# A change to a kernel

A Trainium2 kernel in raw Bass. Each change is traced through the code before it is run; then its result is given, and at the end why.

## The inputs

From the reference program:

~~~python
kernel_name = 'mk_adj_preln_d4_adj_r2_645b92'
~~~

The reference program's inputs, by name, type and shape:

~~~text
x: float32 [64, 128, 128]
adj: float32 [64, 128, 128]
L0_gnn_pool_p: float32 [128]
L0_gnn_W_ih: float32 [384, 128]
L0_gnn_W_hh: float32 [384, 128]
L0_gnn_b_ih: float32 [384]
L0_gnn_b_hh: float32 [384]
L0_gnn_W0: float32 [1, 128, 128]
L1_gnn_W_ioux: float32 [256, 128]
L1_gnn_b_ioux: float32 [256]
L1_gnn_W_iouh: float32 [256, 128]
L1_gnn_b_iouh: float32 [256]
L1_gnn_W_coux: float32 [128, 128]
L1_gnn_b_coux: float32 [128]
L1_gnn_W_couh: float32 [128, 128]
L1_gnn_b_couh: float32 [128]
L2_gnn_eps: float32 [1]
L2_gnn_W1: float32 [128, 256]
L2_gnn_b1: float32 [256]
L2_gnn_W2: float32 [256, 128]
L2_gnn_b2: float32 [128]
L3_gnn_W_rel: float32 [128, 128]
L3_gnn_b_rel: float32 [128]
L3_gnn_W_root: float32 [128, 128]
L3_gnn_ln_gamma: float32 [128]
L3_gnn_ln_beta: float32 [128]
~~~

## The kernel

This version passes the check below. Parts that the changes do not touch are left out, as marked.

~~~python
from contextlib import ExitStack
import concourse.bass as bass
from concourse import mybir
F32 = mybir.dt.float32
BF16 = mybir.dt.bfloat16
ALU = mybir.AluOpType
ACT = mybir.ActivationFunctionType
AX_X = mybir.AxisListType.X
P = 128
UN = 4
BLK = 8
GB = P // BLK
PRO = 24
RING = 2 * UN
SB = 4
LAG = 3
BAND = BLK + LAG - 1
LN_EPS = 1e-5
def need(eng, sem, count):
    if isinstance(count, int) and count <= 0:
        return
    eng.wait_ge(sem, count)
# ... lines 23 to 41 left out
def at(tile, t):
    if isinstance(t, int):
        return tile[:, t, :]
    return tile[:, bass.ds(t, 1), :].rearrange("p a d -> p (a d)")
def rows(tensor, t):
    if isinstance(t, int):
        return tensor[t, :, :]
    return tensor[bass.ds(t, 1), :, :].rearrange("a n m -> n (a m)")
def graph_layers(nc, d, out):
    x, adj = d["x"], d["adj"]
    T, N, D = x.shape
    NBLK = N // BLK
    NG = T // GB
    assert N == P and D == P and T * BLK == 512
    at_scr = nc.dram_tensor("at_scr", (T, N, N), F32, kind="Internal").ap()
    an_scr = nc.dram_tensor("an_scr", (T, N, N), F32, kind="Internal").ap()
    c_scr = nc.dram_tensor("c_scr", (N * BAND, T), F32, kind="Internal").ap()
    h_scr = nc.dram_tensor("h_scr", (N, T, D), F32, kind="Internal").ap()
    with ExitStack() as ctx:
        def sb(name, shape):
            return ctx.enter_context(nc.sbuf_tensor(name, shape, F32))
        def sem(name):
            return ctx.enter_context(nc.semaphore(name))
        banks = [ctx.enter_context(nc.psum_tensor(f"bank{i}", [P, 512], F32)) for i in range(8)]
        ident = sb("ident", [P, P])
# ... lines 67 to 87 left out
        x_res = sb("x_res", [P, T, D])
        xh = sb("xh", [P, 2, N, T])
        h_t, xpb = xh[:, 0, :, :], xh[:, 1, :, :]
        far_cols = NG * NG * NG * SB * BLK
        bdiag = sb("bdiag", [P, (SB + 1) * SB // 2 * T * BLK + 3 * far_cols])
        RUN = [(SB - e) * BLK for e in range(SB)]
        bd_near, o = [], 0
        for run in RUN:
            bd_near.append(bdiag[:, o:o + T * run].rearrange("p (g b i) -> p g b i", g=NG, b=GB))
            o += T * run
        bd_far = bdiag[:, o:o + 3 * far_cols].rearrange("p (c g b i) -> p c g b i", c=3, g=GB, b=SB)
        near_cols = o
        first = sb("first", [P, 52 * T])
        adj_s = first[:, 0:UN * N].rearrange("p (u n) -> p u n", u=UN)
        an_s = first[:, UN * N:2 * UN * N].rearrange("p (u n) -> p u n", u=UN)
        h_a = first[:, 2 * UN * N:3 * UN * N].rearrange("p (u n) -> p u n", u=UN)
# ... lines 104 to 126 left out
        h_b = sb("h_b", [P, UN, D])
# ... lines 128 to 147 left out
        r_ps, z_ps, n_ps = sem("r_gate_sum"), sem("z_gate_sum"), sem("n_gate_sum")
        r_done, z_done, n_done = sem("r_ready"), sem("z_ready"), sem("n_ready")
        hn_done, pre_done, zo_done, m_done, w_ready, omz_done = (sem("hn_scaled"), sem("n_input_ready"), sem("zw_ready"),
                                                       sem("omz_n_ready"), sem("w_ready"), sem("omz_ready"))
        wt_ps, wn_sb = sem("w_new_turned"), sem("w_new_copied")
        out_ps, x1_done = sem("layer0_product"), sem("x1_ready")
        mask_done = sem("adjn_masked")
        cleared = sem("block_diagonals_cleared")
        stB, mvB, rsB0, rsB = sem("stats_b"), sem("mean_var_b"), sem("var_eps_b"), sem("rstd_b")
        nmB, hB = sem("mean_rstd_b"), sem("h_b_ready")
        ht_ps, ht_sb = sem("h_b_turned"), sem("h_t_ready")
        bR, bZ, bN, bAT, bSB, bXA, bW, bO = banks
        def ring(w):
            return slots1[:, w % UN, 2 + w // UN, :]
        W_IH, W_HH, W_0, W_IX, W_IH1, W_CX, W_CH = 0, 3, 6, 7, 9, 11, 12
        def alone(eng):
# ... lines 164 to 177 stand in the diff
        h8 = slots1[:, :, :, :]
        cnt_of = [BLK - 1 - k + (BLK if k >= BLK - LAG else 0) for k in range(BLK)]
        cf_first = [sum(cnt_of[:k]) for k in range(BLK + 1)]
        def cf(k, i):
            o = (cf_first[k] + i) * T
            return first[:, o:o + T]
        coef = early[0:T, 0:N * BAND]
        CHUNKS = N * BAND // P
        cf_turned = wide[:, 0:CHUNKS, :]
        def h32(s):
            tile = early[:, 0:GB * P] if s == 0 else xpb[:, (s - 1) * SB * BLK:s * SB * BLK, :].rearrange("p n b -> p (n b)")
            return tile.rearrange("p (g d) -> p g d", d=P)
        def wide_rows(n):
            return max(0, min(cnt_of[n % BLK], N - 1 - n) - 1)
        def mults(n):
            return sum(1 for i in range(n + 1) if wide_rows(i) > 0)
        def state_and_next(n):
            h_n = xh[:, 0, n, :]
# ... lines 196 to 202 stand in the diff
        s_ctp, s_cts, s_cst = sem("coef_turned"), sem("coef_copied"), sem("coef_stored")
# ... lines 204 to 222 stand in the diff
            return min(SB * (e // SB) + SB, NBLK - 1)
        def group_nodes(e):
            return max(0, e * BLK - LAG), min(N, (e + 1) * BLK - LAG)
        def far_nodes(s):
            return max(0, s * SB * BLK - LAG), (s + 1) * SB * BLK - LAG
        taken = [0]
        slot_space = bdiag[:, :]
        def slots(width=1):
            first = taken[0]
            taken[0] += UN * width
            return slot_space[:, first * P:taken[0] * P].rearrange("p (u n) -> p u n", u=UN)
        st3 = sb("st3", [P, 3, UN, 6])
        mv3 = sb("mv3", [P, 3, UN, 2])
        rs3 = sb("rs3", [P, 3, UN, 3])
        ae_in, ac_in, ae_s = slots(), slots(), slots()
        x2_s, h2_s, agg_s, hid_s = slots(), slots(), slots(), slots(2)
# ... lines 239 to 264 left out
        def _(sp):
            sp.dma_start(x_res[:, 0:PRO, :], x[0:PRO, :, :].rearrange("t n d -> n t d")).then_inc(s_xload[0], 16)
            loads = [0]
            def w(dst, src):
                sp.dma_start(dst, src).then_inc(s_wload, 16)
                loads[0] += 1
            for i, name in ((W_IH, "L0_gnn_W_ih"), (W_HH, "L0_gnn_W_hh"), (W_IX, "L1_gnn_W_ioux"),
                            (W_IH1, "L1_gnn_W_iouh"), (W_CX, "L1_gnn_W_coux"), (W_CH, "L1_gnn_W_couh")):
                c = d[name].shape[0] // P
# ... lines 274 to 277 left out
            for name in ("L0_gnn_b_ih", "L0_gnn_b_hh", "L1_gnn_b_ioux", "L1_gnn_b_iouh", "L1_gnn_b_coux",
                         "L1_gnn_b_couh", "L2_gnn_b1", "L3_gnn_ln_gamma", "L3_gnn_ln_beta"):
                c = d[name].shape[0] // P
# ... lines 281 to 289 left out
            def load_late():
                for dst, src in ((w1[:, :, :], d["L2_gnn_W1"].rearrange("p (c k) -> p c k", c=2)),
# ... lines 292 to 296 left out
                    sp.dma_start(dst, src).then_inc(s_wload3, 16)
            def load_adj(t, q, u, w):
# ... lines 299 to 301 left out
                src = rows(adj, t)
                sp.dma_start(adj_s[:, u, :], src).then_inc(adj_in[u], 16)
            def store_at(t, q, u, w):
                need(sp, at_sb, t + 1)
                dst = rows(at_scr, t)
                sp.dma_start(dst, pa_s[:, u, 1, :]).then_inc(at_out[u], 16)
            def store_adjn(t, q, u, w):
                need(sp, adjn_done, t + 1)
                dst = rows(an_scr, t)
                sp.dma_start(dst, an_s[:, u, :]).then_inc(s_anout[u], 16)
# ... lines 312 to 314 left out
            band = bass.AP(an_scr.tensor, 1, [[N * N, T], [N + 1, N - 1], [1, BAND]])
            sp.wait_ge(s_wt_sb, 5)
            sp.dma_start(coef[:, 0:(N - 1) * BAND].rearrange("b (n i) -> b n i", i=BAND), band).then_inc(s_cts, 16)
            def load_near(e):
                if e % SB == 0 and e > 0:
                    sp.wait_ge(s_acc, e)
                n0, n1 = group_nodes(e)
                run = (near_last(e) - e) * BLK
                for b in range(GB):
                    src = bass.AP(an_scr.tensor, b * NG * N * N + n0 * N + (e + 1) * BLK,
                                  [[N, n1 - n0], [N * N, NG], [1, run]])
                    sp.dma_start(bd_near[e % SB][b:(n1 - n0) * GB:GB, :, b, 0:run], src).then_inc(s_near[e % 2], 16)
            def load_coef_row(m, k):
                n = m * BLK + k
                rows_ = min(cnt_of[k], N - 1 - n)
                src = bass.AP(c_scr.tensor, n * BAND * T, [[0, P], [1, rows_ * T]])
                sp.dma_start(first[:, cf_first[k] * T:(cf_first[k] + rows_) * T], src).then_inc(s_cf[k], 16)
            def store_states(e, count):
                n0, n1 = group_nodes(e)
                sp.wait_ge(s_ta, count)
                sp.dma_start(h_scr[n0:n1, :, :].rearrange("k (b g) d -> (k b) (g d)", g=NG),
                             h8[0:(n1 - n0) * GB, e % SB, :, :].rearrange("p g d -> p (g d)")).then_inc(s_hscr, 16)
            sp.wait_ge(s_cts, 17)
# ... lines 338 to 346 left out
                sp.wait_ge(at_out[u], 16 * (T // UN))
            for m in range(NBLK):
                if 0 < m < NBLK - 1:
                    load_near(m)
                for k in range(BLK):
                    n = m * BLK + k
                    if m < NBLK - 1:
                        sp.wait_ge(s_p2, mults(n))
                        if (m + 1) * BLK + k < N - 1:
                            load_coef_row(m + 1, k)
                    if k == BLK - LAG:
                        store_states(m, m + 1)
                        if m in (SB - 1, 2 * SB - 1, 3 * SB - 1):
                            s = m // SB
                            n0, n1 = far_nodes(s)
# ... lines 362 to 370 stand in the diff
                src = rows(at_scr, t)
                sp.dma_start(ae_in[:, u, :], src).then_inc(in_ld[u], 16)
            def load_x(t, q, u, w):
                need(sp, q_x2, t - UN + 1)
                sp.dma_start(h_in[:, u, :], h_scr[:, t, :] if isinstance(t, int) else
                             h_scr[:, bass.ds(t, 1), :].rearrange("n a d -> n (a d)")).then_inc(in_ld[u], 16)
            def load_ac(t, q, u, w):
                need(sp, q_cvp, t - UN + 1)
                src = rows(at_scr, t)
                sp.dma_start(ac_in[:, u, :], src).then_inc(ac_ld[u], 16)
            def store_out(t, q, u, w):
                need(sp, q_o, t + 1)
                dst = rows(out, t)
                sp.dma_start(dst, o_s[:, u, :]).then_inc(o_st[u], 16)
            sp.wait_ge(s_hscr, 16 * (NBLK + 1))
            sp.wait_ge(s_job_read, len(JOBS))
            sp.wait_ge(s_acc, NBLK - 1)
# ... lines 388 to 391 left out
        def _(pool):
# ... lines 393 to 395 left out
            g.memset(ident[:, :], 0.0).then_inc(s_const, 1)
            g.memset(below[:, :], 1.0).then_inc(s_const, 1)
            pool.wait_ge(s_const, 4)
            g.affine_select(out=ident[:, :], in_=ident[:, :], compare_op=ALU.not_equal, fill=1.0, base=0,
# ... lines 400 to 425 left out
                    alone(pool)
                g.affine_select(out=ring(w), in_=an_s[:, u, :], compare_op=ALU.is_ge, fill=0.0, base=0,
                                pattern=[[-1, P]], channel_multiplier=1).then_inc(mask_done, 1)
            def one_minus_z(t, q, u, w):
                need(pool, m_done, t)
                need(pool, z_done, t + 1)
                if not isinstance(t, int):
                    alone(pool)
                g.tensor_scalar(omz_s[:, :], z_s[:, :], -1.0, 1.0, ALU.mult, ALU.add).then_inc(omz_done, 1)
            def gate_z(t, q, u, w):
                need(pool, w_ready, t + 1)
                g.tensor_tensor(zw_s[:, :], z_s[:, :], w_s[:, u % 2, :], ALU.mult).then_inc(zo_done, 1)
            pipeline(pool, T, [(8, one_minus_z), (8, gate_z), (2, rstd(mv_a, rsA0, mvA, rsA, rs_a)),
                               (11, rstd(mv_b, rsB0, mvB, rsB, rs_b, hB)), (7, mask_adj)])
            def load_far(s, window, done):
# ... lines 441 to 452 stand in the diff
            pool.wait_ge(s_job_read, 4)
            load_far(0, 3, s_far[0])
            pool.wait_ge(s_job_read, 8)
            load_far(1, 3, s_far[0])
            pool.wait_ge(s_job_read, 12)
            load_far(2, 3, s_far[1])
            pool.wait_ge(s_setp, 5)
            def adj_eps(t, q, u, w):
                need(pool, q_agp, t - UN + 1)
                need(pool, in_ld[u], 32 * (q + 1))
                g.tensor_tensor(ae_s[:, u, :], ae_in[:, u, :], eye_eps[:, :], ALU.add).then_inc(q_ae, 1)
            def x2b(t, q, u, w):
                need(pool, q_x2, t + 1)
                if not isinstance(t, int):
                    alone(pool)
# ... lines 468 to 472 left out
        def _(act):
            a = nc.scalar
            a.preload_act_table_set("sigmoid_and_others")
            for c in range(4):
                n = min(4, 13 - 4 * c)
                act.wait_ge(s_wt_ps, c + 1)
                a.activation(w_t[:, 4 * c:4 * c + n, :], banks[c][:, 0:n * P], ACT.Copy).then_inc(s_wt_sb, 1)
            a.activation(bcol[:, :], banks[3][:, P:P + 16], ACT.Copy).then_inc(s_wt_sb, 1)
            act.wait_ge(s_wt_sb, 5)
            a.activation(w_s[:, 0, :], w_t[:, W_0, :], ACT.Copy).then_inc(w_ready, 1)
            act.wait_ge(s_setp, 3)
            act.wait_ge(s_rpn, 1)
            def sig_r(t, q, u, w):
                need(act, r_ps, t + 1)
                need(act, hn_done, t)
                a.activation(r_s[:, :], bR[:, 0:P], ACT.Sigmoid, bias=bias[:, 0:1]).then_inc(r_done, 1)
            def sig_z(t, q, u, w):
                need(act, z_ps, t + 1)
                need(act, zo_done, t)
                a.activation(z_s[:, :], bZ[:, 0:P], ACT.Sigmoid,
# ... lines 493 to 497 left out
            def copy_at(t, q, u, w):
# ... lines 499 to 501 left out
                a.activation(pa_s[:, u, 1, :], bAT[:, 0:P], ACT.Copy).then_inc(at_sb, 1)
            def relu_a(t, q, u, w):
                need(act, xa_ps, t - UN + 1)
                need(act, nmA, q * 2 + u // 2 + 1)
                a.activation(h_a[:, u, :], at(x_res, t), ACT.Relu, bias=rs_a[:, u, 2:3],
                             scale=rs_a[:, u, 1:2]).then_inc(hA, 1)
            def tanh_score(t, q, u, w):
                need(act, pick_done, t - UN + 1)
                need(act, sc_done, t + 1)
                a.activation(th[:, u, :], score[:, u, :], ACT.Tanh, scale=rpn[:, 0:1]).then_inc(th_done, 1)
            def copy_xa(t, q, u, w):
                need(act, out_ps, t - UN + 1)
                need(act, xa_ps, t + 1)
                a.activation(xa_s[:, u, :], bXA[:, 0:2 * P], ACT.Copy).then_inc(xa_sb, 1)
            def copy_wn(t, q, u, w):
                need(act, out_ps, t - 1)
                need(act, wt_ps, t + 1)
                a.activation(wn_s[:, u % 2, :], bW[:, 0:P], ACT.Copy).then_inc(wn_sb, 1)
            def relu_b(t, q, u, w):
                need(act, ht_ps, t - UN + 1)
                need(act, nmB, q * 2 + u // 2 + 1)
                a.activation(h_b[:, u, :], at(x_res, t), ACT.Relu, bias=rs_b[:, u, 2:3],
                             scale=rs_b[:, u, 1:2]).then_inc(hB, 1)
            def copy_ht(t, q, u, w):
                need(act, wt_ps, min(t + 6, T) if isinstance(t, int) else t + 6)
                need(act, ht_ps, t + 1)
                if isinstance(t, int):
                    dst = xh[:, :, :, t:t + 1]
                else:
                    alone(act)
                    dst = xh[:, :, :, bass.ds(t, 1)]
                a.activation(dst, bW[:, P:3 * P].rearrange("p (c n a) -> p c n a", c=2, a=1),
                             ACT.Copy).then_inc(ht_sb, 1)
            pipeline(act, T, [(8, sig_r), (8, sig_z), (5, tanh_score), (8, tanh_n), (3, copy_at), (6, copy_xa),
                              (9, copy_wn), (4, relu_a), (13, relu_b), (14, copy_ht)])
            def gates(n):
                col = n % BLK * T
                need(act, s_rx, n)
                act.wait_ge(s_r2p, n + 1)
                a.activation(rg[:, :], bR[:, col:col + T], ACT.Sigmoid, bias=bias[:, 2:3]).then_inc(s_r2, 1)
                need(act, s_zx, n)
                act.wait_ge(s_z2p, n + 1)
# ... lines 544 to 550 stand in the diff
                need(act, s_hscr, 16 * (e - SB + 1))
                need(act, s_acc, SB * (e // SB) if e < NBLK else 0)
                act.wait_ge(s_tp, e + 1)
                a.activation(h8[0:(n1 - n0) * GB, e % SB, :, :], bank_tr[0:(n1 - n0) * GB, :].rearrange(
                    "p (g d) -> p g d", d=P), ACT.Copy).then_inc(s_ta, 1)
            for n in range(N):
                m, k = n // BLK, n % BLK
                gates(n)
                act.wait_ge(s_c2p, n + 1)
# ... lines 560 to 576 stand in the diff
                need(act, q_nm[0], q * 2 + u // 2 + 1)
                a.activation(h2_s[:, u, :], x2_s[:, u, :], ACT.Relu, bias=rs3[:, 0, u, 2:3],
                             scale=rs3[:, 0, u, 1:2]).then_inc(q_h2, 1)
            def copy_agg(t, q, u, w):
                need(act, q_hip, (t - UN + 1) // 2 if isinstance(t, int) else 2 * q + (u // 2) - 1)
                need(act, q_agp, t + 1)
                a.activation(agg_s[:, u, :], (banks[0], banks[7])[u % 2][:, 0:P], ACT.Copy).then_inc(q_ags, 1)
            def hidden(t, q, u, w):
                if u % 2 == 0:
                    return
                need(act, q_w2p, t - UN + 1)
                need(act, q_hip, q * 2 + u // 2 + 1)
                for c in range(2):
                    a.activation(hid_s[:, u // 2, c, :], banks[1][:, 2 * c * P:2 * (c + 1) * P], ACT.Relu,
                                 bias=bcol[:, 12 + c:13 + c]).then_inc(q_his, 1)
            def relu3(t, q, u, w):
# ... lines 593 to 595 left out
                a.activation(h3_s[:, u, :], x3_s[:, u, :], ACT.Relu, bias=rs3[:, 1, u, 2:3],
                             scale=rs3[:, 1, u, 1:2]).then_inc(q_h3, 1)
            def norm_h3(t, q, u, w):
                need(act, q_n3p, t - UN + 1)
                need(act, q_nm[2], q * 2 + u // 2 + 1)
                a.activation(n3_s[:, u, :], h3_s[:, u, :], ACT.Identity, bias=rs3[:, 2, u, 2:3],
                             scale=rs3[:, 2, u, 1:2]).then_inc(q_n3, 1)
            def turn_g(t, q, u, w):
                need(act, q_cvp, t - UN + 1)
                need(act, q_n3p, t + 1)
                a.activation(g3_s[:, u, :], banks[3][:, 0:P], ACT.Identity, bias=bcol[:, 15:16],
                             scale=bcol[:, 14:15]).then_inc(q_g3, 1)
            def copy_y1(t, q, u, w):
                need(act, q_cvp, t - UN + 1)
                need(act, q_y1p, t + 1)
                a.activation(y1_s[:, u, :], banks[4 + u % 2][:, 0:P], ACT.Copy).then_inc(q_y1, 1)
# ... lines 612 to 614 left out
        def _(dve):
# ... lines 616 to 618 left out
            v.scalar_tensor_tensor(out=junk[:, 0, :], in0=p_bc[:, :], scalar=1.0, in1=p_bc[:, :], op0=ALU.mult,
                                   op1=ALU.mult, accum_out=pn2[:, :]).then_inc(s_setp, 1)
# ... lines 621 to 625 left out
            v.tensor_scalar(bias[:, 5:6], bias[:, 3:4], -1.0, None, ALU.mult).then_inc(s_setp, 1)
            dve.wait_ge(s_const, 7)
            def spread_of(src, st, st_sem):
                def step(t, q, u, w):
                    v.bn_stats(st[:, u, :], src(t, u)).then_inc(st_sem, 1)
# ... lines 631 to 639 left out
            def mean_rstd(mv, rs, rs_sem, h_sem, out_sem):
                def step(t, q, u, w):
# ... lines 642 to 646 left out
                    v.scalar_tensor_tensor(out=rs[:, two, 2:3], in0=mv[:, two, 0:1], scalar=-1.0, in1=rs[:, two, 1:2],
                                           op0=ALU.mult, op1=ALU.mult).then_inc(out_sem, 1)
                return step
            def score_a(t, q, u, w):
                need(dve, hA, t + 1)
                v.scalar_tensor_tensor(out=junk[:, 0, :], in0=h_a[:, u, :], scalar=1.0, in1=p_bc[:, :], op0=ALU.mult,
                                       op1=ALU.mult, accum_out=score[:, u, :]).then_inc(sc_done, 1)
            def stats_a(t, q, u, w):
                if isinstance(t, int):
                    dve.wait_ge(s_xload[t >= PRO], 16 if t < PRO else 16 * X_LOADS)
                elif not xload[0]:
# ... lines 658 to 669 left out
            def sum4(t, q, u, w):
                need(dve, dv, t * 3 + 2)
                v.tensor_scalar(dsum[:, u, 3:4], dsum[:, u, 0:1], 0.0, dsum[:, u, 2:3], ALU.not_equal,
                                ALU.mult).then_inc(dv, 1)
            def rank1(t, q, u, w):
                need(dve, sb_ps, t + 1)
                v.tensor_scalar(junk[:, 1, :], bSB[:, 0:P], score[:, u, :], 0.0, ALU.is_gt, ALU.add,
                                accum_out=cnt[:, u, 0:1])
            def rank1b(t, q, u, w):
                v.scalar_tensor_tensor(out=junk[:, 2, :], in0=bSB[:, 0:P], scalar=score[:, u, :], in1=below[:, :],
                                       op0=ALU.is_equal, op1=ALU.mult, accum_out=cnt[:, u, 1:2]).then_inc(rk, 1)
            def scale_adj(t, q, u, w):
                need(dve, s_anout[u], 16 * q)
                need(dve, mask_done, t - UN + 1)
                v.tensor_tensor(an_s[:, u, :], adj_s[:, u, :], bSB[:, P:2 * P], ALU.mult).then_inc(adjn_done, 1)
# ... lines 685 to 687 left out
            def rank3(t, q, u, w):
# ... lines 689 to 691 left out
                v.tensor_scalar(pa_s[:, u, 0, :], iota[:, :], cnt[:, u, 2:3], th[:, u, :], ALU.is_equal,
                                ALU.mult).then_inc(pick_done, 1)
            def gate_n(t, q, u, w):
                need(dve, n_ps, t + 1)
                need(dve, r_done, t + 1)
                v.scalar_tensor_tensor(out=hn_s[:, :], in0=bN[:, P:2 * P],
                                       scalar=bcol[:, 5:6], in1=r_s[:, :],
                                       op0=ALU.add, op1=ALU.mult).then_inc(hn_done, 1)
# ... lines 700 to 703 left out
            def new_w(t, q, u, w):
                need(dve, omz_done, t + 1)
                need(dve, n_done, t + 1)
                v.tensor_tensor(m_s[:, :], omz_s[:, :], n_s[:, :], ALU.mult).then_inc(m_done, 1)
# ... lines 708 to 712 left out
            def x1(t, q, u, w):
                need(dve, out_ps, t + 1)
                v.tensor_tensor(at(x_res, t), at(x_res, t), bO[:, 0:P], ALU.add).then_inc(x1_done, 1)
            def stats_b(t, q, u, w):
                need(dve, x1_done, t + 1)
                if not isinstance(t, int):
                    alone(dve)
                spread_of(lambda t, u: at(x_res, t), st_b, stB)(t, q, u, w)
            pipeline(dve, T, [(8, gate_n), (4, sum2), (8, gate_n2), (5, rank1), (5, rank1b), (8, new_w),
                              (3, mean_rstd(mv_a, rs_a, rsA, hA, nmA)), (4, sum3),
                              (12, mean_rstd(mv_b, rs_b, rsB, hB, nmB)), (8, new_w2),
                              (5, scale_adj), (5, rank2), (10, x1), (1, stats_a), (4, sum4), (5, rank3),
                              (10, stats_b), (1, aggregate(st_a, mv_a, stA, mvA)), (4, score_a), (3, row_sum),
                              (10, aggregate(st_b, mv_b, stB, mvB))])
            dve.wait_ge(s_ctp, 1)
# ... lines 728 to 739 stand in the diff
                dve.wait_ge(s_r2, n + 1)
# ... lines 741 to 777 stand in the diff
                if wide_rows(n):
                    more = wide_rows(n)
                    dve.wait_ge(s_h, n + 1)
                    need(dve, s_wide, adds[0])
                    o = (cf_first[k] + 1) * T
# ... lines 783 to 788 stand in the diff
            v.tensor_scalar(eye_eps[:, :], ident[:, :], eps1[:, 0:1], None, ALU.mult).then_inc(s_setp, 1)
            def x2(t, q, u, w):
                need(dve, q_x2b, t - UN + 1)
                need(dve, q_h2, t - UN + 1)
                need(dve, in_ld[u], 32 * (q + 1))
                v.tensor_tensor(x2_s[:, u, :], at(x_res, t), h_in[:, u, :], ALU.add).then_inc(q_x2, 1)
            def x3(t, q, u, w):
                need(dve, q_x3h, t - UN + 1)
                need(dve, q_h3, t - UN + 1)
                need(dve, q_x2b, t + 1)
                need(dve, q_w2p, t + 1)
                v.tensor_tensor(x3_s[:, u, :], at(x_res, t), (banks[2], banks[6])[u % 2][:, 0:P],
                                ALU.add).then_inc(q_x3, 1)
            def spread3(i, src, ready):
                def step(t, q, u, w):
                    need(dve, ready, t + 1)
                    v.bn_stats(st3[:, i, u, :], src[:, u, :]).then_inc(q_st[i], 1)
# ... lines 806 to 827 left out
        def _(pe):
# ... lines 829 to 831 left out
            for i in range(13):
                ins = turn(banks[i // 4][:, (i % 4) * P:(i % 4 + 1) * P], w_nat[:, i, :], ident[:, :])
                if i % 4 == 3:
                    ins.then_inc(s_wt_ps, 1)
            turn(banks[3][:, P:P + 16], b_nat[:, :], ident[0:16, 0:16]).then_inc(s_wt_ps, 1)
            pe.wait_ge(s_wt_sb, 5)
            def add(out_, l, r, start=False):
                return mm(out_, l, r, start=start, stop=True, skip_group_check=True)
            def turn_adj(t, q, u, w):
                need(pe, at_sb, t)
                need(pe, adj_in[u], 16 * (q + 1))
                turn(bAT[:, 0:P], adj_s[:, u, :], ident[:, :]).then_inc(at_ps, 1)
            def spread(t, q, u, w):
# ... lines 845 to 847 left out
                turn(bSB[:, 0:P], score[:, u, :].to_broadcast([P, P]), ident[:, :])
                turn(bSB[:, P:2 * P], dsum[:, u, 3:4].to_broadcast([P, P]), ident[:, :]).then_inc(sb_ps, 1)
            def pick_rows(t, q, u, w):
# ... lines 851 to 854 left out
                mm(bXA[:, 0:2 * P], h_a[:, u, :], pa_s[:, u, :, :].rearrange("p c n -> p (c n)"),
                   start=True, stop=True).then_inc(xa_ps, 1)
            def gru_in(t, q, u, w):
                need(pe, xa_sb, t + 1)
                for bank, done, w in ((bR, r_done, W_IH), (bZ, z_done, W_IH + 1), (bN, pre_done, W_IH + 2)):
                    need(pe, done, t)
                    add(bank[:, 0:P], w_t[:, w, :], xa_s[:, u, 0:P], True)
            def gru_state(t, q, u, w):
# ... lines 863 to 865 left out
                add(bZ[:, 0:P], w_t[:, W_HH + 1, :], w_s[:, u % 2, :]).then_inc(z_ps, 1)
            def turn_w(t, q, u, w):
# ... lines 868 to 870 left out
                turn(bW[:, 0:P], w_s[:, (u + 1) % 2, :], ident[:, :]).then_inc(wt_ps, 1)
            def layer0(t, q, u, w):
                need(pe, x1_done, t)
                need(pe, wn_sb, t + 1)
                mm(bO[:, 0:P], xa_s[:, u, P:2 * P], wn_s[:, u % 2, :], start=True, stop=True).then_inc(out_ps, 1)
            def turn_h(t, q, u, w):
# ... lines 877 to 880 left out
                turn(bW[:, P:2 * P], h_b[:, u, :], ident[:, :])
                mm(bW[:, 2 * P:3 * P], h_b[:, u, :], ring(w), start=True, stop=True).then_inc(ht_ps, 1)
            def coef_turns(t, q, u, w):
                if isinstance(t, int) and t == T - 1:
                    pe.wait_ge(s_cts, 16)
# ... lines 886 to 888 left out
                    for c in range(CHUNKS):
                        bank = (bAT, bSB)[c // 8]
                        ins = turn(bank[:, c % 8 * T:(c % 8 + 1) * T], coef[:, c * P:(c + 1) * P], ident[0:T, 0:T])
                    ins.then_inc(s_ctp, 1)
            pipeline(pe, T, [(8, gru_state), (10, layer0), (6, pick_rows), (5, spread), (14, turn_h), (9, turn_w),
                             (3, turn_adj), (7, gru_in), (13, coef_turns)])
            def own(bank, w, m, j):
                n0 = m * BLK + 2 * j
                add(bank[:, 2 * j * T:(2 * j + 2) * T], w_t[:, w, :], h_t[:, n0:n0 + 2, :].rearrange("p n b -> p (n b)"),
                    j == 0)
            def turn_group(e):
                n0, n1 = group_nodes(e)
                pe.wait_ge(s_h, n1)
                need(pe, s_ta, e)
                for gg in range(NG):
                    ins = turn(bank_tr[0:(n1 - n0) * GB, gg * P:(gg + 1) * P], states[:, n0 * T + gg:n1 * T:NG],
                               ident[:, :])
                ins.then_inc(s_tp, 1)
            def near(e, target, groups):
                n0, n1 = group_nodes(e)
# ... lines 909 to 944 stand in the diff
            pe.wait_ge(x1_done, T)
            pe.wait_ge(z_done, T)
            pe.wait_ge(pre_done, T)
            own(bR, W_IX, 0, 0)
            own(bZ, W_IX + 1, 0, 0)
            add(bR[:, 0:T], w_t[:, W_IH1, :], xpb[:, 0, :]).then_inc(s_r2p, 1)
            add(bZ[:, 0:T], w_t[:, W_IH1 + 1, :], xpb[:, 0, :]).then_inc(s_z2p, 1)
            for n in range(N):
                m, k = n // BLK, n % BLK
                goes_on = m < NBLK - 1
                if k < BLK // 2:
                    need(pe, s_hc, n)
                    own(bN, W_CX, m, k)
# ... lines 958 to 965 stand in the diff
                pe.wait_ge(s_rx, n + 1)
                add(bN[:, k * T:(k + 1) * T], w_t[:, W_CH, :], rx[:, :]).then_inc(s_c2p, 1)
                if n == N - 1:
                    break
                if k == BLK - 1:
# ... lines 971 to 987 stand in the diff
                if k in (1, 3, 5, 7):
                    pe.wait_ge(s_omz, n + 1)
                    own(bZ, W_IX + 1, *((m, k // 2 + 1) if k < BLK - 1 else (m + 1, 0)))
                pe.wait_ge(s_xa, nxt)
                add(r_col, w_t[:, W_IH1, :], xp_a)
                pe.wait_ge(s_p1, nxt)
                add(r_col, w_t[:, W_IH1, :], p1).then_inc(s_r2p, 1)
                pe.wait_ge(s_h, nxt)
                add(z_col, w_t[:, W_IH1 + 1, :], xpb[:, nxt, :]).then_inc(s_z2p, 1)
            turn_group(NBLK)
            pe.wait_ge(s_ta, NBLK + 1)
            pe.wait_ge(s_hc, N)
            pe.wait_ge(s_wload3, 16 * NW3)
            def aggregate(t, q, u, w):
                need(pe, q_ags, t - 1)
# ... lines 1003 to 1014 left out
            def mlp_out(t, q, u, w):
# ... lines 1016 to 1018 left out
                col = slice((u % 2) * P, (u % 2 + 1) * P)
                mm(bank[:, 0:P], hid_s[:, u // 2, 0, col], w2[:, 0, :], start=True, stop=False)
                mm(bank[:, 0:P], hid_s[:, u // 2, 1, col], w2[:, 1, :], start=False, stop=True).then_inc(q_w2p, 1)
            def turn_n3(t, q, u, w):
                need(pe, q_g3, t)
                need(pe, q_n3, t + 1)
                turn(banks[3][:, 0:P], n3_s[:, u, :], ident[:, :]).then_inc(q_n3p, 1)
# ... lines 1026 to 1039 left out
def kernel(**inputs):
# ... lines 1041 to 1046 left out
    for name in _INS:
        a = _np.ascontiguousarray(inputs[name])
        arrays[f"in_{name}_dram"] = a
        dram[name] = nc.dram_tensor(f"in_{name}_dram", a.shape, _mybir.dt.from_np(a.dtype), kind="ExternalInput").ap()
    out = nc.dram_tensor("out_0_dram", inputs["x"].shape, _mybir.dt.float32, kind="ExternalOutput").ap()
# ... lines 1052 to 1054 left out
~~~

## The check

Each version is built for the chip and then run in the instruction-level simulator with its race detector on. The run must end, and the outputs must be finite and agree with the reference within bounds. A version can fail by a data race, a semaphore race, a deadlock, NaN or inf, wrong values, a read of memory that it has not written, or a refusal by the build. The simulator fills memory that was never written with NaN and refuses most reads of bytes that still belong to an earlier tile. The race detector takes semaphore waits and drains, with what follows from them, as order. Queue order serves between TensorE's matmuls and transposes, except in the row-tile case below; on another engine it does not order a compute instruction's write after an earlier compute instruction's read, whatever the distance. It also counts as data races, when nothing orders them, two engines on one PSUM bank and 32-partition quadrant, reads included; two matmuls from different row tiles of one tiling mode into one bank and quadrant; and two Pool instructions in which different Q7 cores both read or both write the same 16 partitions, the cores being counted from each operand's start partition. A wait on an engine's compute instruction covers its earlier compute instructions. Most reads of SBUF or PSUM bytes last written under another tensor's name are refused, padding included.

## Change 1, to the kernel above

~~~diff
--- before.py
+++ after.py
@@ -164,14 +164,11 @@
             eng.sem_inc(s_alone, 1)
         rg = sb("rg", [P, T])
         zg = sb("zg", [P, T])
-        omz = sb("omz", [P, T])
         hc = sb("hc", [P, T])
         rx = sb("rx", [P, T])
-        c_zx = sb("c_zx", [P, T])
-        c_omz = sb("c_omz", [P, T])
-        known = sb("known", [P, 2, T])
+        terms = sb("terms", [P, 5, T])
+        omz, zx, c_omz, c_zx, xp_a = (terms[:, i, :] for i in range(5))
         fresh = sb("fresh", [P, 2, T])
-        zx, xp_a = known[:, 0, :], known[:, 1, :]
         t1, p1 = fresh[:, 0, :], fresh[:, 1, :]
         wide = sb("wide", [P, 2 * BLK + 1, T])
         p2, p2_far = wide[:, 0:BLK + 1, :], wide[:, BLK + 1:2 * BLK + 1, :]
@@ -196,7 +193,7 @@
             return bass.AP(h_n.tensor, h_n.offset, [h_n.ap[0], [(N + 1) * T, 2], [1, T]])
         s_r2p, s_z2p, s_c2p = sem("r2_sum"), sem("z2_sum"), sem("c2_sum")
         s_r2, s_z2, s_omz, s_hc = sem("r2_ready"), sem("z2_ready"), sem("omz2_ready"), sem("hc_ready")
-        s_rx, s_zx, s_czx, s_comz = sem("rx_ready"), sem("zx_ready"), sem("c_zx_ready"), sem("c_omz_ready")
+        s_rx, s_zx, s_cc = sem("rx_ready"), sem("zx_ready"), sem("c_terms_ready")
         s_xa, s_p1, s_t1, s_h = sem("xp_known_part"), sem("p1_ready"), sem("t1_ready"), sem("h_and_next_xp_ready")
         s_p2, s_wide = sem("p2_ready"), sem("wide_added")
         s_cf = [sem(f"coef_row{k}") for k in range(BLK)]
@@ -204,19 +201,19 @@
         s_near = [sem(f"near_adj{e}") for e in range(2)]
         s_far = [sem("far_adj"), sem("far_adj_last")]
         s_tp, s_ta = sem("states_turned"), sem("states_copied")
-        s_acc, s_base = sem("block_sum"), sem("block_sum_copied")
-        s_job, s_job_read = sem("far_sum"), sem("far_sum_copied")
+        s_acc, s_acc_read = sem("near_sum"), sem("near_sum_added")
+        s_job, s_job_read = sem("far_sum"), sem("far_sum_added")
         s_hscr, s_h32 = sem("states_stored"), sem("states_loaded")
         states = h_t.rearrange("p n b -> p (n b)")
-        bank_acc, bank_tr, bank_job = bAT, bXA, bW
+        acc_banks, bank_tr, job_banks = (bAT, bSB), bXA, (bW, bO)
         JOBS = ((4, 1, 1, (0,), 1, 0), (4, 2, 1, (0,), 1, 1), (4, 3, 1, (0,), 1, 2), (4, 4, 1, (0,), 1, 3),
-                (5, 1, 2, (0,), 2, 0), (5, 3, 2, (0,), 2, 1), (6, 1, 2, (0,), 2, 2), (7, 2, 2, (0,), 2, 3),
+                (5, 1, 1, (0,), 2, 0), (5, 3, 1, (0,), 2, 1), (6, 2, 2, (0,), 2, 2), (7, 2, 2, (0,), 2, 3),
                 (8, 1, 1, (1,), 2, 0), (8, 2, 1, (1,), 2, 1), (8, 3, 1, (1,), 2, 2), (8, 4, 1, (1,), 2, 3),
-                (9, 1, 4, (0, 1), 3, 0), (10, 1, 4, (0, 1), 3, 1), (11, 0, 2, (0, 1), 3, 2), (11, 2, 3, (0, 1), 3, 3),
+                (9, 1, 2, (0, 1), 3, 0), (9, 3, 2, (0, 1), 3, 1), (10, 1, 4, (0, 1), 3, 2), (11, 1, 4, (0, 1), 3, 3),
                 (12, 1, 1, (2,), 3, 0), (12, 2, 1, (2,), 3, 1), (12, 3, 1, (2,), 3, 2), (12, 4, 1, (2,), 3, 3))
         FAR_SLOT = {(0, 1): 0, (0, 2): 1, (1, 2): 2, (0, 3): 0, (1, 3): 1, (2, 3): 2}
-        def jobs_before(m):
-            return sum(1 for job in JOBS if job[0] < m)
+        def even_rows(count):
+            return ((0, count),) if count % GB == 0 else ((0, count // GB * GB), (count // GB * GB, count))
         def far_width(window):
             return min(SB * BLK, N - (SB * window + 1) * BLK)
         def near_last(e):
@@ -362,9 +359,9 @@
                             sp.wait_ge(s_hscr, 16 * (m + 1))
                             sp.wait_ge(s_zx, s * SB * BLK)
                             sp.wait_ge(out_ps, T)
-                            src = bass.AP(h_scr.tensor, n0 * T * D, [[T * D, n1 - n0], [GB * D, SB], [1, GB * D]])
-                            sp.dma_start(h32(s)[0:(n1 - n0) * SB, :, :].rearrange("p g d -> p (g d)"), src).then_inc(
-                                s_h32, 16)
+                            for p0, p1 in even_rows((n1 - n0) * SB):
+                                src = bass.AP(h_scr.tensor, n0 * T * D + p0 * GB * D, [[GB * D, p1 - p0], [1, GB * D]])
+                                sp.dma_start(h32(s)[p0:p1, :, :].rearrange("p g d -> p (g d)"), src).then_inc(s_h32, 16)
             store_states(NBLK, NBLK + 1)
             def load_ae(t, q, u, w):
                 need(sp, q_ae, t - UN + 1)
@@ -441,12 +438,14 @@
                 n0, n1 = far_nodes(s)
                 slot, width = FAR_SLOT[s, window], far_width(window)
                 for b in range(SB):
-                    src = bass.AP(an_scr.tensor, b * GB * N * N + n0 * N + (SB * window + 1) * BLK,
-                                  [[N, n1 - n0], [N * N, GB], [1, width]])
-                    g.dma_start(bd_far[b:(n1 - n0) * SB:SB, slot, :, b, 0:width], src).then_inc(done, 16)
+                    for r0, r1 in even_rows(n1 - n0):
+                        src = bass.AP(an_scr.tensor, b * GB * N * N + (n0 + r0) * N + (SB * window + 1) * BLK,
+                                      [[N, r1 - r0], [N * N, GB], [1, width]])
+                        g.dma_start(bd_far[b + r0 * SB:r1 * SB:SB, slot, :, b, 0:width], src).then_inc(done, 16)
             pool.wait_ge(cleared, 2)
             for u in range(UN):
                 pool.wait_ge(s_anout[u], 16 * (T // UN))
+            pool.wait_ge(s_cf[BLK - 1], 16)
             load_far(0, 1, s_far[0])
             load_far(0, 2, s_far[0])
             load_far(1, 2, s_far[0])
@@ -544,7 +543,7 @@
                 a.activation(zg[:, :], bZ[:, col:col + T], ACT.Sigmoid,
                              bias=bias[:, 3:4]).then_inc(s_z2, 1)
                 need(act, s_t1, n)
-                a.activation(omz[:, :], bZ[:, col:col + T], ACT.Sigmoid, scale=-1.0,
+                a.activation(omz, bZ[:, col:col + T], ACT.Sigmoid, scale=-1.0,
                              bias=bias[:, 5:6]).then_inc(s_omz, 1)
             def copy_states(e):
                 n0, n1 = group_nodes(e)
@@ -560,17 +559,6 @@
                 a.activation(hc[:, :], bN[:, k * T:(k + 1) * T], ACT.Tanh, bias=bias[:, 4:5]).then_inc(s_hc, 1)
                 if k == BLK - LAG:
                     copy_states(m)
-                if k == BLK - 2 and m < NBLK - 1:
-                    act.wait_ge(s_acc, m + 1)
-                    a.activation(xpb[:, n + 2:n + 2 + BLK, :], bank_acc[:, :].rearrange("p (i b) -> p i b", b=T),
-                                 ACT.Copy).then_inc(s_base, 1)
-                for item, (m0, k0, parts, sources, window, quarter) in enumerate(JOBS):
-                    if (m0, k0 + parts - 1) == (m, k):
-                        first_node, width = (SB * window + 1) * BLK, far_width(window)
-                        act.wait_ge(s_job, item + 1)
-                        a.activation(xpb[:, first_node:first_node + width, quarter:T:SB],
-                                     bank_job[:, 0:width * GB].rearrange("p (n b) -> p n b", b=GB),
-                                     ACT.Copy).then_inc(s_job_read, 1)
             copy_states(NBLK)
             def relu2(t, q, u, w):
                 need(act, q_agp, t - UN + 1)
@@ -728,12 +716,22 @@
             v.tensor_copy(cf_turned[:, 0:8, :], bAT[:, :].rearrange("p (c b) -> p c b", b=T))
             v.tensor_copy(cf_turned[:, 8:CHUNKS, :], bSB[:, 0:(CHUNKS - 8) * T].rearrange("p (c b) -> p c b", b=T)).then_inc(
                 s_cts, 1)
-            adds = [0]
-            def add_wide(to, rows_):
-                count = rows_.shape[1]
+            adds, added = [0], [0]
+            def add_rows(to, rows_, done, count):
+                n1 = to + rows_.shape[1]
+                need(dve, done, count[0])
+                v.tensor_tensor(xpb[:, to:n1, :], xpb[:, to:n1, :], rows_, ALU.add).then_inc(done, 1)
+                count[0] += 1
+            def add_wide(n):
+                dve.wait_ge(s_p2, mults(n))
+                tile = p2_far if n % BLK == BLK - 2 else p2
+                add_rows(n + 2, tile[:, 0:wide_rows(n), :], s_wide, adds)
+            def add_near(m, first_row, last_row):
+                if first_row == 0:
+                    dve.wait_ge(s_acc, m)
                 need(dve, s_wide, adds[0])
-                v.tensor_tensor(xpb[:, to:to + count, :], xpb[:, to:to + count, :], rows_, ALU.add).then_inc(s_wide, 1)
-                adds[0] += 1
+                add_rows(m * BLK + first_row, acc_banks[m % 2][:, first_row * T:(last_row + 1) * T].rearrange(
+                    "p (i b) -> p i b", b=T), s_acc_read, added)
             for n in range(N):
                 m, k = n // BLK, n % BLK
                 x_n = xpb[:, n, :]
@@ -741,37 +739,32 @@
                 need(dve, s_h, n)
                 v.tensor_tensor(rx[:, :], rg[:, :], x_n, ALU.mult).then_inc(s_rx, 1)
                 if n > 0 and wide_rows(n - 1):
-                    dve.wait_ge(s_p2, mults(n - 1))
-                    if k == BLK - LAG + 1:
-                        add_wide(n + 1, p2[:, 0:1, :])
-                    elif k == BLK - 1:
-                        dve.wait_ge(s_base, m + 1)
-                        add_wide(n + 1, p2_far[:, :, :])
-                    else:
-                        add_wide(n + 1, p2[:, 0:wide_rows(n - 1), :])
+                    add_wide(n - 1)
                 dve.wait_ge(s_z2, n + 1)
                 v.tensor_tensor(zx, zg[:, :], x_n, ALU.mult).then_inc(s_zx, 1)
+                if k == BLK - 1 and n < N - 1:
+                    add_near(m + 1, 0, 1)
                 if n < N - 1:
                     dve.wait_ge(s_cf[k], 16 * (m + 1))
+                    dve.wait_ge(s_omz, n + 1)
                     dve.wait_ge(s_zx, n + 1)
-                    v.tensor_tensor(c_zx[:, :], cf(k, 0), zx, ALU.mult).then_inc(s_czx, 1)
-                    dve.wait_ge(s_omz, n + 1)
-                    v.tensor_tensor(c_omz[:, :], cf(k, 0), omz[:, :], ALU.mult).then_inc(s_comz, 1)
-                    dve.wait_ge(s_czx, n + 1)
+                    v.tensor_tensor(terms[:, 2:4, :], first[:, cf_first[k] * T:(cf_first[k] + 1) * T].rearrange(
+                        "p (a b) -> p a b", a=1).to_broadcast([P, 2, T]), terms[:, 0:2, :], ALU.mult).then_inc(s_cc, 1)
+                    dve.wait_ge(s_cc, n + 1)
                     need(dve, s_wide, adds[0])
-                    v.tensor_tensor(xp_a, xpb[:, n + 1, :], c_zx[:, :], ALU.add).then_inc(s_xa, 1)
+                    need(dve, s_acc_read, added[0])
+                    v.tensor_tensor(xp_a, xpb[:, n + 1, :], c_zx, ALU.add).then_inc(s_xa, 1)
                     dve.wait_ge(s_hc, n + 1)
-                    dve.wait_ge(s_comz, n + 1)
-                    v.tensor_tensor(p1, c_omz[:, :], hc[:, :], ALU.mult).then_inc(s_p1, 1)
-                    v.tensor_tensor(t1, omz[:, :], hc[:, :], ALU.mult).then_inc(s_t1, 1)
+                    v.tensor_tensor(p1, c_omz, hc[:, :], ALU.mult).then_inc(s_p1, 1)
+                    v.tensor_tensor(t1, omz, hc[:, :], ALU.mult).then_inc(s_t1, 1)
                     dve.wait_ge(s_xa, n + 1)
                     dve.wait_ge(s_p1, n + 1)
                     dve.wait_ge(s_t1, n + 1)
-                    v.tensor_tensor(state_and_next(n), known[:, :, :], fresh[:, :, :], ALU.add).then_inc(s_h, 1)
+                    v.tensor_tensor(state_and_next(n), terms[:, 1:5:3, :], fresh[:, :, :], ALU.add).then_inc(s_h, 1)
                 else:
                     dve.wait_ge(s_omz, n + 1)
                     dve.wait_ge(s_hc, n + 1)
-                    v.tensor_tensor(t1, omz[:, :], hc[:, :], ALU.mult).then_inc(s_t1, 1)
+                    v.tensor_tensor(t1, omz, hc[:, :], ALU.mult).then_inc(s_t1, 1)
                     dve.wait_ge(s_zx, n + 1)
                     dve.wait_ge(s_t1, n + 1)
                     v.tensor_tensor(h_t[:, n, :], t1, zx, ALU.add).then_inc(s_h, 1)
@@ -783,6 +776,18 @@
                     to = p2_far if k == BLK - 2 else p2
                     v.tensor_tensor(to[:, 0:more, :], first[:, o:o + more * T].rearrange("p (i b) -> p i b", b=T),
                                     h_t[:, n:n + 1, :].to_broadcast([P, more, T]), ALU.mult).then_inc(s_p2, 1)
+                if m > 0 and k == 0:
+                    add_near(m, 2, 4)
+                if m > 0 and k == 1:
+                    add_near(m, 5, 7)
+                for item, (m0, k0, parts, sources, window, quarter) in enumerate(JOBS):
+                    if (m0, k0 + parts - 1) == (m, k):
+                        first_node, width = (SB * window + 1) * BLK, far_width(window)
+                        dst = xpb[:, first_node:first_node + width, quarter:T:SB]
+                        dve.wait_ge(s_job, item + 1)
+                        need(dve, s_job_read, item)
+                        v.tensor_tensor(dst, dst, job_banks[item % 2][:, 0:width * GB].rearrange("p (n b) -> p n b", b=GB),
+                                        ALU.add).then_inc(s_job_read, 1)
             dve.wait_ge(s_wload3, 16 * NW3)
             v.tensor_scalar(eps1[:, :], eps1[:, :], 1.0, None, ALU.add).then_inc(s_setp, 1)
             dve.wait_ge(s_setp, 4)
@@ -909,36 +914,33 @@
                 kk = (n1 - n0) * GB
                 cols = slice((target - e - 1) * BLK, (target - e) * BLK)
                 for gg in groups:
-                    add(bank_acc[:, :].rearrange("p (i b g) -> p g b i", g=NG, i=BLK)[:, gg, :, :], h8[0:kk, e % SB, gg, :],
-                        bd_near[e % SB][0:kk, gg, :, cols])
-            def open_block(target):
-                need(pe, s_base, target - 1)
-                need(pe, s_job_read, jobs_before(SB * ((target - 1) // SB)) + (4 if target > SB else 0))
-                if target == 1:
-                    pe.wait_ge(s_ctp, 1)
-                    pe.wait_ge(s_cts, 17)
-                n0 = target * BLK
-                add(bank_acc[:, :], ident[:, :], xpb[:, n0:n0 + BLK, :].rearrange("p n b -> p (n b)"), True)
+                    opens = e == (target - 1) // SB * SB and gg == 0
+                    if opens:
+                        need(pe, s_acc_read, 3 * (target - 2))
+                    if opens and target < 3:
+                        pe.wait_ge(s_cts, 17)
+                    ins = add(acc_banks[target % 2][:, :].rearrange("p (i b g) -> p g b i", g=NG, i=BLK)[:, gg, :, :],
+                              h8[0:kk, e % SB, gg, :], bd_near[e % SB][0:kk, gg, :, cols], opens)
+                return ins
             def far(m, k):
                 for item, (m0, k0, parts, sources, window, quarter) in enumerate(JOBS):
                     if m == m0 and k0 <= k < k0 + parts:
-                        width, first_node = far_width(window), (SB * window + 1) * BLK
+                        width = far_width(window)
                         products = [(s, i) for s in sources for i in range(SB)]
                         part = k - k0
                         if part == 0:
-                            need(pe, s_job_read, item)
-                            pe.wait_ge(s_far[0], 16 * SB * (5 if window == 3 else 3))
+                            need(pe, s_job_read, item - 1)
+                            pe.wait_ge(s_far[0], 16 * SB * (7 if window == 3 else 4))
                             if 2 in sources:
                                 pe.wait_ge(s_far[1], 16 * SB)
-                            pe.wait_ge(s_h32, 16 * (max(sources) + 1))
-                            add(bank_job[:, 0:width * GB], ident[:, :], xpb[:, first_node:first_node + width, quarter:T:SB],
-                                True)
+                            pe.wait_ge(s_h32, 16 * (max(sources) + 2))
                         for s, i in products[part * len(products) // parts:(part + 1) * len(products) // parts]:
                             n0, n1 = far_nodes(s)
                             kk = (n1 - n0) * SB
-                            ins = add(bank_job[:, 0:width * GB].rearrange("p (n b i) -> p i b n", b=SB, i=SB)[:, i, :, :],
-                                      h32(s)[0:kk, quarter + SB * i, :],
-                                      bd_far[0:kk, FAR_SLOT[s, window], quarter + SB * i, :, 0:width])
+                            ins = add(job_banks[item % 2][:, 0:width * GB].rearrange(
+                                "p (n b i) -> p i b n", b=SB, i=SB)[:, i, :, :], h32(s)[0:kk, quarter + SB * i, :],
+                                bd_far[0:kk, FAR_SLOT[s, window], quarter + SB * i, :, 0:width],
+                                (s, i) == products[0])
                         if part == parts - 1:
                             ins.then_inc(s_job, 1)
             pe.wait_ge(ht_sb, T)
@@ -958,8 +960,6 @@
                 if k == BLK - LAG:
                     turn_group(m)
                 if k == BLK - 2 and goes_on:
-                    if m % SB == 0:
-                        open_block(m + 1)
                     pe.wait_ge(s_ta, m + 1)
                     pe.wait_ge(s_near[m % 2], 16 * GB * (m // 2 + 1))
                     near(m, m + 1, (0, 1))
@@ -971,17 +971,13 @@
                     own(bR, W_IX, m + 1, 0)
                 elif k in (0, 2, 4):
                     own(bR, W_IX, m, k // 2 + 1)
-                if k == 0 and goes_on and m % SB > 0:
-                    open_block(m + 1)
                 if 1 <= k < BLK - LAG and goes_on:
                     early = [(e, gg) for e in range(m - m % SB, m) for gg in range(NG)]
                     for e, gg in early[3 * (k - 1):3 * k]:
                         near(e, m + 1, (gg,))
                 far(m, k)
                 if k == BLK - 2 and goes_on:
-                    near(m, m + 1, (2, 3))
-                    pe.wait_ge(s_p2, mults(n - 1))
-                    add(bank_acc[:, :], ident[:, :], p2[:, 1:BLK + 1, :].rearrange("p i b -> p (i b)")).then_inc(s_acc, 1)
+                    near(m, m + 1, (2, 3)).then_inc(s_acc, 1)
                 nxt = n + 1
                 col = nxt % BLK * T
                 r_col, z_col = bR[:, col:col + T], bZ[:, col:col + T]
~~~

### Trace

1. Hunks in order.
 - `terms` [P,5,T] replaces `omz`, `c_zx`, `c_omz`, `known`; index 0 omz, 1 zx, 2 c_omz, 3 c_zx, 4 xp_a.
 - `s_cc` replaces `s_czx`/`s_comz`.
 - `s_acc_read` replaces `s_base`; `acc_banks` = (bAT, bSB), `job_banks` = (bW, bO); JOBS is retimed; `even_rows` is added.
 - SP: the `h32` load may be two DMAs on `s_h32`.
 - Pool: `load_far` is split by `even_rows`, plus a wait on `s_cf[7]`.
 - ACT: `omz` is retargeted; the copies of block and far sums into `xpb` are removed.
 - DVE: `add_rows`, `add_wide`, `add_near`, one fused coefficient product, in-place far adds.
 - PE: `open_block` and the identity seeds are removed; start flags move to the first product; wait counts change.

2. Constants: T*BLK = 512 gives T = 64, NG = 4, NBLK = 16, GB = 16.

3. Does the fused product map correctly? `terms[:, 2:4, :]` = cf × `terms[:, 0:2, :]` gives c_omz = cf·omz and c_zx = cf·zx. `terms[:, 1:5:3, :]` selects 1 and 4, zx and xp_a, added to t1 and p1. Both products are gated by `s_omz`, `s_zx`, and their readers by `s_cc`. ACT rewrites omz after `need(act, s_t1, n)`; t1 follows the fused product and p1 on DVE, so all omz reads are covered. PE's read of xp_a precedes the `s_r2p` increment on which the next `s_r2` rests. The mapping and its order hold.

4. Near sums in PSUM. Target 1 uses bSB and target 2 uses bAT. For m % 4 = 0 the first product is `near(m, m + 1, (0, 1))` with e = m, gg = 0, so `opens` is true. For m = 1 the first is e = 0, gg = 0 at k = 1, also opening. For m = 3 there are 12 early products, three at each of k = 1..4. A start clears the bank's bits, so each other gg, on its own columns, overwrites first and then adds, as the Trainium skill's PSUM page describes. Reuse waits for `3 * (target - 2)`, exactly the three adds of the target two before. The first two targets wait for `s_cts` 17, after DVE's coefficient copies. For job banks, `ht_sb` T and `x1_done` T cover the earlier readers of bW and bO, and `item - 1` covers their reuse.

5. `h32` counts. far_nodes(0) = 0..29, so 116 rows become (0,112),(112,116), two DMAs; s = 1 and s = 2 have 128 rows, one DMA each. Totals are 32, 48, 64, matching `16 * (max(sources) + 2)`. T*D = SB*GB*D, so the merged source pattern addresses the same rows.

6. `s_far` counts. For s = 0, 29 rows become (0,16),(16,29), two DMAs per b; s = 1 has 32 rows, one. The first three loads give (2 + 2 + 1)·4 = 20 DMAs, 320. PE waits `16 * SB * 4` = 256. With (0,3) and (1,3) the total is (5 + 2 + 1)·4 = 32 DMAs, 512; PE waits for 448. Does another wait cover the remainder? The `s_h32` and `s_job_read` waits say nothing about these Pool DMAs, and no other printed PE line before `m` = 12 does. A job at window 2 with source 1, (8,1), reads slot 2, whose four DMAs may be outside the 256, and the Trainium skill says DMAs on one queue need not complete in order. This is a fault, reachable from m = 4 (n = 33), where the 256 can be met by different DMAs.

7. DVE adds into `xpb`: which rows does each add touch, and what orders the pairs? `add_rows` reads and writes `xpb[:, to:n1, :]` and waits only on its own `done` semaphore. `add_near` first waits `s_wide` to `adds[0]`, so near-after-wide is ordered. `add_wide` waits `s_p2` and `s_wide`, but not `s_acc_read`.

8. First trip, n = 7 (k = 7): add_wide(6), then `add_near(1, 0, 1)` on rows 8..9. Before xp_a there is `need(dve, s_acc_read, added[0])` with 1, so at n = 8 `add_wide(7)`, rows 9..15, is ordered behind it.

9. n = 8 (m = 1, k = 0): after the state add and the p2 product, `add_near(m, 2, 4)` reads and writes rows 10, 11, 12 and raises `s_acc_read` to 2. Then n = 9 (k = 1): waits for `s_r2` 10 and `s_h` 9, then rx, then `add_wide(8)`. wide_rows(8) = cnt_of[0] − 1 = 6, so it reads and writes rows 10..15. Rows 10..12 overlap.

10. Does any wait between them cover the near add?
 - `s_h` 9 is raised by n = 8's state add, issued before it.
 - `s_p2` mults(8) is raised by n = 8's product, also before it.
 - `s_wide` counts only earlier wide adds.
 - `s_r2` 10 comes from ACT after `s_rx` 9 and `s_r2p` 10. The latter rests on `s_xa` 9, `s_p1` 9 and earlier PE work. All these DVE increments precede the near add.
 - PE at m = 1, k = 1 opens target 2 with `3 * (2 - 2)` = 0, so it does not wait for it.
 The first `s_acc_read` wait of iteration 9 is in front of xp_a, after `add_wide(8)`.

11. Does queue order serve? Both are VectorE instructions. The check says that off TensorE queue order does not order a write after an earlier read, at any distance, and the near add reads rows 10..12 that the wide add writes. The wide add also reads what the near add wrote; the Trainium skill states that the pipeline drain does not make a same-engine read-after-write safe. The rx between is an observed mitigation on the chip, not a wait. The pair is unordered.

12. A middle trip repeats it: at the end of k = 1, `add_near(m, 5, 7)` writes m·8+5..7, and at k = 2 `add_wide` covers m·8+3..7 with the same waits. The last block, m = 15, does so too: at n = 121, wide_rows(120) = min(7, 7) − 1 = 6, rows 122..127.

13. Far adds against near adds: item 3 writes rows from 40 at (4, 4). `add_near(5, 0, 1)` comes at (4, 7), after waits on `s_cc` increments from DVE instructions issued after the far add, so that pair is covered.

14. Operands and hangs. Each new DVE add has one PSUM and one SBUF input, fp32, with an SBUF output, which is legal. The Pool wait `s_cf[7]` ≥ 16 needs the first row load, while the second waits on DVE progress through the first. The SP lines issuing that first load are left out. No cycle appears in the printed lines: PE's far and near products wait only for reads of items or targets two back.

15. Weighing: the missing order between `add_near` and the following `add_wide` is present on every schedule and appears at n = 9. The short `s_far` counts come later, at n = 33 onward, and would be a semaphore or data race. The forecast is a data race on `xpb` rows 10..12.

Verdict before the run: it fails with a data race (chance of passing: 4 in 100).

### Result

The version failed with a data race.

~~~text
RaceCondition: Single-core race (core 0)
READ(xh) without proper synchronization with prior op WRITE(xh) which is DVE instruction #1370, but this READ is only synchronized with DVE instructions through #1369.
Prior Instruction I-7754 : DVE TensorTensor wait:S[near_sum_added]>=1 out=[dt.float32@xh_set+8832:[[16384, 128], [1, 192]]] in=[dt.float32@xh_set+8832:[[16384, 128], [1, 192]], dt.float32@bank4_set+128:[[512, 128], [1, 192]]] op=AluOpType.add  update:S[near_sum_added]++1
Current Instruction I-7760 : DVE TensorTensor wait:S[wide_added]>=8 out=[dt.float32@xh_set+8832:[[16384, 128], [1, 384]]] in=[dt.float32@xh_set+8832:[[16384, 128], [1, 384]], dt.float32@wide_set:[[1088, 128], [1, 384]]] op=AluOpType.add  update:S[wide_added]++1
~~~

## Trying a fix

Steps 7 and 9 to 11 found it: #1370 is `add_near(1, 2, 4)`, and I-7760, holding only `wide_added` >= 8, is `add_wide(8)`; both start at row 10. The repair supplies a `s_acc_read` wait inside `add_wide`. Step 6's short `s_far[0]` counts are mended too.

~~~diff
--- before.py
+++ after.py
@@ -726,4 +726,5 @@
                 dve.wait_ge(s_p2, mults(n))
                 tile = p2_far if n % BLK == BLK - 2 else p2
+                need(dve, s_acc_read, added[0])
                 add_rows(n + 2, tile[:, 0:wide_rows(n), :], s_wide, adds)
             def add_near(m, first_row, last_row):
@@ -931,5 +932,5 @@
                         if part == 0:
                             need(pe, s_job_read, item - 1)
-                            pe.wait_ge(s_far[0], 16 * SB * (7 if window == 3 else 4))
+                            pe.wait_ge(s_far[0], 16 * SB * (8 if window == 3 else 5))
                             if 2 in sources:
                                 pe.wait_ge(s_far[1], 16 * SB)
~~~

Every wide add now follows all near adds issued before it, in every block. The added wait counts only earlier DVE instructions, so it closes no cycle. The far waits become 320 and 512, the full totals; later loads start only after `s_job_read` 4 and 8, hence after the counted increments. Far adds lie behind waits on later DVE work. The left-out lines remain the main risk. Chance of passing: 86 in 100.

The patched version passed the check.

The run confirms the two edits together; the patched version was not run on a chip. The `s_acc_read` wait cures the fault and keeps the change. It adds order at `k` = 1 and `k` = 2 of the blocks from `m` = 1 on; for other values of `k` the wait before xp_a has already met it. No run tested the far counts alone, so that hunk's need rests on the recount of its DMAs.

## Why change 1 failed

The rule that decides is the check's: semaphore waits and drains, with what follows from them, are order, and the place of the two adds in VectorE's queue did not serve. VectorE adds on the same rows that are counted by two semaphores therefore need a wait that covers the earlier one, or an explicit drain. Step 11 argues first from the write after the near add's read; the message reports the other hazard of the same pair, the wide add's read after the near add's write. Before the change the block sum reached `xpb` through ScalarE, `dve.wait_ge(s_base, m + 1)` stood before the wide add that met it, and `s_wide` chained the rest.

The statement that step 11 cites agrees that the drain does not make a same-engine read-after-write safe, but one intervening DVE op removed the stale read where that was measured, and rx intervenes. Harm on a chip is therefore unsettled.

The trace in hindsight. Steps 9 and 10 decided it: the message bears out the rows of step 9 and the missing wait of step 10.

One step is false. Step 14 says the products "wait only for reads of items or targets two back"; `far` also waits on `s_far[0]`, `s_far[1]` and `s_h32`, and `near` on `s_cts`. The no-cycle claim survives, since the patched version ran to its end.

Step 6 recounts correctly, but the message does not test it, and no version with the short counts alone was run. The patched version waits for 320 and 512, so it lacks that fault. Step 14's remark on the first `s_cf` load rested on left-out lines.

To carry over. When sums become in-place adds on one engine other than TensorE, counted by separate semaphores, check for every pair of adds with overlapping rows that the later one comes after a wait that covers the earlier one, or after an explicit drain. The wait may be on the earlier add's own counter or on an increment of a later compute instruction of that engine, as `s_cc` serves for the far adds in step 13. When a load is split into more DMAs, recount every wait on its semaphore.
